# A change to a kernel

A Trainium2 kernel in raw Bass. Each change is traced through the code before it is run; then its result is given, and at the end why.

## The inputs

The reference program's inputs, by name, type and shape:

~~~text
x: float32 [625, 1024]
src: int32 [20000]
dst: int32 [20000]
edge_type_8: int32 [20000]
L0_gnn_W: float32 [1024, 1024]
L0_gnn_a: float32 [1, 2048]
L1_gnn_weight: float32 [8, 1024, 1024]
L1_gnn_root: float32 [1024, 1024]
L1_gnn_bias: float32 [1024]
L1_gnn_w_gate: float32 [2048, 1024]
L1_gnn_b_gate: float32 [1024]
~~~

## The kernel

This version passes the check below. Parts that the changes do not touch are left out, as marked.

~~~python
import concourse.bass as bass
from concourse import mybir
from contextlib import ExitStack
def gat_rgcn_kernel(nc, dst_cols, src_cols, type_cols, dst_units, xT, x, weights, a, bias, b_gate, counts_dram, out):
    f32 = mybir.dt.float32
    f32r = mybir.dt.float32r
    bf16 = mybir.dt.bfloat16
    f16 = mybir.dt.float16
    i32 = mybir.dt.int32
    i16 = mybir.dt.int16
    ALU = mybir.AluOpType
    ACT = mybir.ActivationFunctionType
    X = mybir.AxisListType.X
    ds = bass.ds
    N, D = x.shape
    P = 128
    KT = D // P
    NT = -(-N // P)
    NP = NT * P
    H2 = D // 2
    R = counts_dram.shape[0]
    EPS = 1e-5
    SLOPE = 0.1
    FLT_MAX = 3.4028234e38
    TILES = dst_cols.shape[1]
    BODY = 5
    SLOT = [0, 1, 2, 0, 3]
    SLOTS = 1 + max(SLOT)
    SLOT_BEFORE = [max(b for b in range(2 * BODY) if b < s + BODY and SLOT[b % BODY] == SLOT[s]) % BODY for s in range(BODY)]
    ALL_TILES = -(-TILES // BODY) * BODY
    SUB = 2
    UNITS = dst_units.shape[0]
    WIN = P // R
    WINDOWS = NP // WIN
    PER = P // WIN
    CODES = NT * R
    SPLIT = NP // 2
    NE = N + N % 2
    NCOL = [(0, 320), (320, NE - 320)]
    PART_A = H2 // P
    RING = 4
    STEPS = R + 1
    ITEMS = 1 + 2 * KT
    GB = 3
    SUMS = 2 * KT
    def rows(t):
        return P if t < NT - 1 else N - P * (NT - 1)
    C_dram = nc.dram_tensor("C_dram", (R, NT, P, NP), f32, kind="Internal").ap()
    ctx = ExitStack()
    with ctx:
        def sem(name):
            return ctx.enter_context(nc.semaphore(name))
        def sb(name, shape, dt, where=ctx):
            return where.enter_context(nc.sbuf_tensor(name, shape, dt))
        M_hi = [sb("M_hi0", [P, KT, NP], f32r)]
        M_lo = [sb("M_lo0", [P, KT, NP], f32r)]
        w_raw = [sb(f"w_raw{b}", [P, H2], f32) for b in range(RING)]
        w_hi = [sb(f"w_hi{b}", [P, H2], f32r) for b in range(RING)]
        w_lo = [sb(f"w_lo{b}", [P, H2], f32r) for b in range(RING)]
        ident_r = sb("ident", [P, P], f32r)
        ones_r = sb("ones_r", [P, P], f32r)
        eps_col = sb("eps_col", [P, 1], f32)
        alr = sb("alr", [P, 2 * NT], f32)
        rowsum = sb("rowsum", [P, NT], f32)
        mv = sb("mv", [P, NT, 2], f32)
        scale = [sb(f"scale{b}", [P, NT], f32) for b in range(2)]
        rstd = sb("rstd", [P, NT], f32)
        stats = sb("stats", [P, NT, 2, 6], f32)
        dots = sb("dots", [P, 4 * NT], f32)
        key = sb("key", [P, ALL_TILES], f32)
        table = sb("table", [P, NP], f16)
        ident = ident_r[:, :].bitcast(f32)
        ones = ones_r[:, :].bitcast(f32)
        with ExitStack() as first:
            xT_raw = sb("xT_raw", [P, KT, N], f32, first)
            iota_i = sb("iota_i", [P, NP], i32, first)
        M1 = sb("M1", [P, 2, KT, NP], f32r)
        M_lo.append(M1[:, 0, :, :])
        M_hi.append(M1[:, 1, :, :])
        h_parts = M1[:, :, :, :].rearrange("p s a b -> p s (a b)").rearrange("p s (l t n) -> p (s l) t n", l=2, t=NT)
        def h_part(low, half, t, p=P):
            return h_parts[0:p, 2 * half + low, t, :]
# ... lines 83 to 104 left out
                reach = sb("reach", [WINDOWS, 2, SUB * UNITS], f32, setup)
            att16 = sb("att16", [P, NT, NP], i16, early)
            hot = sb("hot", [P, SLOTS * NP], bf16, early)
            with ExitStack() as dotting:
                a_bc = sb("a_bc", [P, 2 * D], f32, dotting)
            al_bc = sb("al_bc", [P, NP], f32, early)
            tmp = [sb(f"tmp{b}", [P, NP], f32, early) for b in range(2)]
            diag = tmp[0]
        with ExitStack() as late:
            x1_hi = sb("x1_hi", [P, NT, D], f32r, late)
            x1_lo = sb("x1_lo", [P, NT, D], f32r, late)
            u = sb("u", [P, NT, D], f32, late)
            z = sb("z", [P, NT, D], f32, late)
            with ExitStack() as elu:
                gt = [sb(f"gt{b}", [P, D], f32, elu) for b in range(2)]
                et = [sb(f"et{b}", [P, D], f32, elu) for b in range(2)]
            with ExitStack() as agg:
                C_hi = sb("C_hi", [P, NT, NP], f32r, agg)
            xf = sb("xf", [P, NT, D], f32, late)
        g_parts = [m[:, :, :].rearrange("p a b -> p (a b)") for m in (M_hi[0], M_lo[0])]
        def last_w(low, k):
            return g_parts[low][:, k * H2:(k + 1) * H2]
        ps = ctx.enter_context(nc.psum_tensor("ps", [P, 8 * H2], f32))
        def bank(b, p=P, c0=0, c=H2):
            return ps[0:p, b * H2 + c0:b * H2 + c0 + c]
        def pair(b, p=P):
            return ps[0:p, 2 * b * H2:2 * (b + 1) * H2]
        def xw_bank(t):
            return t if t < NT - 1 else 7
        SUM_BANK = 7
        def turn_bank(j, part):
            return 6 if (j, part) == (NT - 1, 1) else 4
        def turn_blocks(part):
            return (0, PART_A) if part == 0 else (PART_A, NT)
        def hp_pair(t):
            return t % 4
        def x1T_pair(t):
            return 1 + t % 3
# ... lines 143 to 148 left out
        raw_here = [sem(f"raw_here{b}") for b in range(RING)]
        w_hi_done = sem("w_hi_done")
        w_lo_done = sem("w_lo_done")
        w_used = sem("w_used")
        pool_consts = sem("pool_consts")
        dve_step = sem("dve_step")
# ... lines 155 to 170 left out
        u_ready = sem("u_ready")
        u_drained = sem("u_drained")
# ... lines 173 to 197 left out
        g_ready = sem("g_ready")
        g_drained = sem("g_drained")
        scale_ready = sem("scale_ready")
        sum_hi_done = sem("sum_hi_done")
        uT_ready = sem("uT_ready")
        uT_hi_done = sem("uT_hi_done")
        uT_lo_done = sem("uT_lo_done")
        tanh_done = sem("tanh_done")
        xf_done = sem("xf_done")
        d_done = sem("d_done")
        var_done = sem("var_done")
        std2_done = sem("std2_done")
        y2_done = sem("y2_done")
        out_done = sem("out_done")
        SEG_Z = 2
        SEG_U = 4
        SEG_G = SEG_U + 2 * STEPS
        def chunk_rows(n, k):
            block = n // 2 if n < SEG_Z else STEPS + 2 if n < SEG_U else n // 2 - 1
            return block * D + k * P, (n % 2) * H2
        def used_before(n):
            return n * (KT - 1)
        def filled(n):
            return n * NT + NT
        def last_bank(t):
            return 5 + t if t < GB else t - GB
        EARLY = 2 * NT
        ALL = KT * NT
        SPREAD = 18
        def items(w):
            lo, hi = [EARLY + (ALL - EARLY) * v // SPREAD for v in (w, w + 1)] if w < SPREAD else (ALL, ALL)
            return [divmod(i, NT) for i in range(lo, hi)]
        SPLIT_AT = {RING: 0, RING + 1: 1, RING + 2: 3, RING + 3: 6}
        DRAIN_FROM = SPREAD - 2
        AL_W = DRAIN_FROM + NT
        E_W = [AL_W + 2, AL_W + 4, AL_W + 8, AL_W + 10, AL_W + 14]
        def mult_w(j):
            return max(E_W[j] + 3, PER * j + 13)
        def hp_w(j, t):
            return min(mult_w(j) + 3 + t, WINDOWS - 1)
        PE_ENGINE, DVE_ENGINE = mybir.EngineType.PE, mybir.EngineType.DVE
        def window_range(engine, w):
            why = "a count of tiles of the edge list, worked out above"
            _, lo_hi = nc.values_load_multi_w_load_instructions(
                lohi_row[0:1, w, :], engines=(engine,), min_val=0, max_val=ALL_TILES - BODY + 1, skip_runtime_bounds_check_because=why)
            return lo_hi
        block = ctx.enter_context(nc.Block())
        @block.sync
        def _(sp):
            def load_chunk(n, k, at=None, first=False):
                if not first:
                    sp.wait_ge(w_lo_done, 8 * n + k - RING + 1)
                r0, c0 = at or chunk_rows(n, k)
                sp.dma_start(w_raw[k % RING][:, :], weights[ds(r0, P), c0:c0 + H2]).then_inc(raw_here[k % RING], 16)
            def load_ahead(n, last=False):
                for k in range(KT):
                    if k < KT - RING:
                        load_chunk(n, k + RING)
                    elif not last:
                        load_chunk(n + 1, k + RING - KT)
            def flush(j):
                sp.wait_ge(window_copied, PER * (j + 1) + 1)
                for m in range(NT):
                    sp.dma_start(C_dram[:, m, :, j * P:(j + 1) * P].rearrange("r p n -> p r n"),
                                 Cst[j % 2][:, m, :, :].bitcast(f32)).then_inc(flushed[j], 16)
            def load_counts(i):
                sp.dma_start(C_hi[:, :, :].bitcast(f32), C_dram[ds(i, 1), :, :, :].rearrange("o m p n -> p (o m) n"))\
                  .then_inc(c_here, 16)
            sp.dma_start(units_i[:, :], dst_units).then_inc(edges_here, 16)
            sp.dma_start(ints[:, 0, :], dst_cols).then_inc(edges_here, 16)
            sp.dma_start(ints[:, 1, :], src_cols).then_inc(edges_here, 16)
            sp.dma_start(ints[:, 2, :], type_cols).then_inc(edges_here, 16)
            for k in range(KT):
                if k < RING:
                    load_chunk(0, k, first=True)
                sp.dma_start(xT_raw[:, k, :], xT[k * P:(k + 1) * P, :]).then_inc(xT_here[k], 16)
            sp.dma_start(a_bc[:, :], a[0, :].partition_broadcast(P)).then_inc(a_here, 16)
            load_ahead(0)
            load_ahead(1)
            for j in range(NT - 1):
                flush(j)
            for j in range(NT - 1):
                sp.wait_ge(flushed[j], 16 * NT)
            sp.wait_ge(turned, 2 * (NT - 1))
            for t in range(NT):
                even = P if t < NT - 1 else rows(t) // 16 * 16
                sp.dma_start(u[0:even, t, :], x[t * P:t * P + even, :]).then_inc(x_here[t], 16)
                if even < rows(t):
                    sp.dma_start(u[even:rows(t), t, :], x[t * P + even:N, :]).then_inc(x_here[t], 16)
            flush(NT - 1)
            sp.wait_ge(y_done, NT)
            sp.wait_ge(flushed[NT - 1], 16 * NT)
            load_counts(0)
            sp.wait_ge(turned, 2 * NT)
            for t in range(NT):
                sp.dma_start(z[:, t, :], b_gate.partition_broadcast(P)).then_inc(z_here, 16)
            load_ahead(SEG_Z)
            sp.wait_ge(x1T_ready, NT)
            sp.wait_ge(x1_lo_done, NT)
            for t in range(NT):
                sp.dma_start(u[:, t, :], bias.partition_broadcast(P)).then_inc(u_here, 16)
            load_ahead(SEG_Z + 1)
            def step_loads(i, last):
                for h in range(2):
                    n = 2 * i + SEG_U + h
                    for k in range(KT - RING):
                        load_chunk(n, k + RING, at=((i + 1) * D + (k + RING) * P, h * H2))
                    for k in range(RING):
                        load_chunk(n + 1, k, at=((i + 1 + h) * D + k * P, (1 - h) * H2))
                if not last:
                    sp.wait_ge(g_ready, ITEMS * (i + 1))
                    load_counts(i + 1)
            with sp.Fori(0, R // 2 - 1) as j:
                for s in range(2):
                    step_loads(2 * j + s, False)
            step_loads(R - 2, False)
            step_loads(R - 1, True)
            for n in range(SEG_U + 2 * R, SEG_G + 2):
                load_ahead(n, last=n == SEG_G + 1)
            for t in range(NT - 1):
                sp.wait_ge(y2_done, t + 1)
                sp.dma_start(out[t * P:(t + 1) * P, :], u[:, t, :]).then_inc(out_done, 16)
            sp.wait_ge(y2_done, NT)
            even = rows(NT - 1) // 16 * 16
            for r0, r1 in ((0, even), (even, rows(NT - 1))):
                sp.dma_start(out[P * (NT - 1) + r0:P * (NT - 1) + r1, :], u[r0:r1, NT - 1, :]).then_inc(out_done, 16)
            sp.wait_ge(out_done, 16 * (NT + 1))
        @block.gpsimd
        def _(pool):
            pool.iota(iota_i[:, :], pattern=[[1, CODES], [P // 2, WIN]], base=0, channel_multiplier=0).then_inc(pool_consts, 1)
            pool.iota(part_col[:, :], pattern=[[0, 1]], base=0, channel_multiplier=1,
                      allow_small_or_imprecise_dtypes=True).then_inc(pool_consts, 1)
            pool.iota(iota_s[:, :], pattern=[[1, P]], base=0, channel_multiplier=0,
                      allow_small_or_imprecise_dtypes=True).then_inc(pool_consts, 1)
            pool.iota(iota_up[:, :, :], pattern=[[1, SUB], [SUB, UNITS]], base=1, channel_multiplier=0,
                      allow_small_or_imprecise_dtypes=True).then_inc(pool_consts, 1)
            pool.iota(iota_down[:, :, :], pattern=[[-1, SUB], [-SUB, UNITS]], base=1000, channel_multiplier=0,
                      allow_small_or_imprecise_dtypes=True).then_inc(pool_consts, 1)
            pool.iota(iota_body[:, :], pattern=[[BODY, ALL_TILES // BODY]], base=0, channel_multiplier=0,
                      allow_small_or_imprecise_dtypes=True).then_inc(pool_consts, 1)
            def split_chunk(n, k):
                pool.wait_ge(w_hi_done, 8 * n + k + 1)
                pool.tensor_tensor(w_lo[k % RING][:, :], w_raw[k % RING][:, :], w_hi[k % RING][:, :].bitcast(f32),
                                   ALU.subtract).then_inc(w_lo_done, 1)
            def last_chunk(k):
                pool.wait_ge(w_hi_done, 8 * (SEG_G + 1) + k + 1)
                pool.tensor_tensor(last_w(1, k), w_raw[k % RING][:, :], last_w(0, k).bitcast(f32),
                                   ALU.subtract).then_inc(w_lo_done, 1)
            def minus_x(t):
                r = slice(0, rows(t))
                pool.wait_ge(tanh_done, t + 1)
                pool.wait_ge(xf_done, t + 1)
                pool.tensor_tensor(u[r, t, :], u[r, t, :], xf[r, t, :], ALU.subtract).then_inc(d_done, 1)
            def split_ahead(n, last=False):
                for k in range(KT):
                    if k < KT - RING:
                        split_chunk(n, k + RING)
                    elif not last:
                        split_chunk(n + 1, k + RING - KT)
            pool.wait_ge(window_counted, WINDOWS)
            for k in range(RING):
                split_chunk(SEG_Z, k)
            for t in range(NT):
                pool.wait_ge(x1_hi_done, t + 1)
                pool.tensor_tensor(x1_lo[0:rows(t), t, :], u[0:rows(t), t, :], x1_hi[0:rows(t), t, :].bitcast(f32),
                                   ALU.subtract).then_inc(x1_lo_done, 1)
            split_ahead(SEG_Z)
            split_ahead(SEG_Z + 1)
            with pool.Fori(0, R // 2) as j:
                for half in range(4):
                    split_ahead(4 * j + SEG_U + half)
            split_ahead(SEG_U + 2 * R)
            pool.wait_ge(g_drained, ITEMS + ITEMS * R)
            for k in range(KT):
                split_chunk(SEG_U + 2 * R + 1 + (k + RING) // KT, (k + RING) % KT)
                if k < NT:
                    r = slice(0, rows(k))
                    pool.tensor_tensor(xf[r, k, :], x1_hi[r, k, :].bitcast(f32), x1_lo[r, k, :].bitcast(f32), ALU.add)\
                        .then_inc(xf_done, 1)
            for k in range(KT):
                if k < RING:
                    split_chunk(SEG_G, k + RING)
                else:
                    last_chunk(k - RING)
                if k >= KT - NT:
                    minus_x(k - KT + NT)
            for k in range(RING, KT):
                last_chunk(k)
        @block.scalar
        def _(act):
            act.sem_inc(window_copied, 1)
            def split_chunk(n, k, first=False):
                act.wait_ge(raw_here[k % RING], 32 * n + 16 * (k // RING) + 16)
                if not first:
                    m, j = (n, k - RING) if k >= RING else (n - 1, k + KT - RING)
                    if j == KT - 1:
                        act.wait_ge(u_ready, filled(m))
                    else:
                        act.wait_ge(w_used, used_before(m) + j + 1)
                nc.scalar.copy(w_hi[k % RING][:, :], w_raw[k % RING][:, :]).then_inc(w_hi_done, 1)
            def split_ahead(n, last=False):
                for k in range(KT):
                    if k < KT - RING:
                        split_chunk(n, k + RING)
                    elif not last:
                        split_chunk(n + 1, k + RING - KT)
            for k in range(KT):
                if k < RING:
                    split_chunk(0, k, first=True)
                act.wait_ge(xT_here[k], 16)
                nc.scalar.copy(M_hi[0][:, k, 0:N], xT_raw[:, k, :]).then_inc(xT_hi_done, 1)
            for k in range(RING):
                split_chunk(0, k + RING)
            def copy_h(half, t):
                act.wait_ge(u_ready, NT * half + t + 1)
                nc.scalar.copy(h_part(0, half, t, rows(t)), bank(xw_bank(t), rows(t))).then_inc(h_hi_done, 1)
            for t in range(NT):
                copy_h(0, t)
            for k in range(RING):
                split_chunk(1, k)
            def copy_window(w):
                j, v = divmod(w, PER)
                act.wait_ge(window_counted, w + 1)
                if v == 0 and j >= 2:
                    act.wait_ge(flushed[j - 2], 16 * NT)
                    act.wait_ge(turned, 2 * (j - 1))
                nc.scalar.copy(Cst[j % 2][:, :, :, v * WIN:(v + 1) * WIN].rearrange("p m r d -> p (m r) d")
                               .rearrange("p (b q) d -> p b q d", b=2),
                               ps[:, 5 * H2:7 * H2].rearrange("p (b n) -> p b n", b=2)[:, :, 0:SPLIT]
                               .rearrange("p b (q d) -> p b q d", d=WIN)).then_inc(window_copied, 1)
            def copy_turned(j, part):
                m0, m1 = turn_blocks(part)
                act.wait_ge(turned, 2 * j + part + 1)
                nc.scalar.copy(att16[:, j, m0 * P:m1 * P], bank(turn_bank(j, part), c=(m1 - m0) * P)).then_inc(turned_read, 1)
            def add_ar(j):
                act.wait_ge(al_copied, 1)
                if j >= 2:
                    act.wait_ge(attT_lo_done, j - 1)
                nc.scalar.activation(tmp[j % 2][:, :], al_bc[:, :], ACT.Identity, bias=alr[:, NT + j:NT + j + 1])\
                  .then_inc(sum_done, 1)
            def exp_e(j):
                act.wait_ge(leaky_done, j + 1)
                nc.scalar.activation(tmp[j % 2][:, :], tmp[j % 2][:, :], ACT.Exp, scale=-1.0).then_inc(exp_done, 1)
            def att_high(j):
                act.wait_ge(att_done, j + 1)
                nc.scalar.copy(M_hi[0][:, j, :], tmp[j % 2][:, :]).then_inc(attT_hi_done, 1)
            for w in range(WINDOWS):
# ... lines 445 to 472 left out
            def exp_relu(t):
                act.wait_ge(hp_ready, t + 1)
                if t == 0:
                    act.wait_ge(rowsum_done, 1)
                if t >= 2:
                    act.wait_ge(y_done, t - 1)
                s = rowsum[0:rows(t), t:t + 1]
                nc.scalar.activation(et[t % 2][0:rows(t), :], pair(hp_pair(t), rows(t)), ACT.Exp, scale=s).then_inc(elu_exp, 1)
                nc.scalar.activation(gt[t % 2][0:rows(t), :], pair(hp_pair(t), rows(t)), ACT.Relu, scale=s).then_inc(hp_read, 1)
            def std(t0, t1):
                act.wait_ge(y_done, t1)
                nc.scalar.activation(rstd[:, t0:t1], mv[:, t0:t1, 1], ACT.Sqrt, bias=eps_col[:, :]).then_inc(std_done, 1)
            def x1T_high(t):
                act.wait_ge(x1T_ready, t + 1)
                nc.scalar.copy(M_hi[0][:, :, t * P:t * P + rows(t)],
                               pair(x1T_pair(t)).rearrange("p (k n) -> p k n", k=KT)[:, :, 0:rows(t)]).then_inc(x1T_hi_done, 1)
# ... lines 489 to 499 left out
            for t in range(NT):
                nc.scalar.copy(x1_hi[0:rows(t), t, :], u[0:rows(t), t, :]).then_inc(x1_hi_done, 1)
            split_ahead(SEG_Z)
            split_ahead(SEG_Z + 1)
            def sums_high(i, odd, half):
                for e in range(half * SUMS // 2, (half + 1) * SUMS // 2):
                    c0, cn = NCOL[e % 2]
                    act.wait_ge(g_ready, ITEMS * i + e + 2)
                    nc.scalar.copy(M_hi[1 - odd][:, e // 2, c0:c0 + cn], bank(5 + (e + 1) % GB, c=cn)).then_inc(sum_hi_done, 1)
            def step_work(i, odd):
                for half in range(2):
                    split_ahead(2 * i + SEG_U + half)
                    sums_high(i, odd, half)
            with act.Fori(0, R // 2) as j:
                for s in range(2):
                    step_work(2 * j + s, s)
            def last_chunk(k):
                act.wait_ge(raw_here[k % RING], 32 * (SEG_G + 1) + 16 * (k // RING) + 16)
                if k == 0:
                    act.wait_ge(u_ready, filled(SEG_G - 1))
                nc.scalar.copy(last_w(0, k), w_raw[k % RING][:, :]).then_inc(w_hi_done, 1)
            def turned_u(t, kh):
                act.wait_ge(uT_ready, kh * NT + t + 1)
                nc.scalar.copy(M_hi[1][:, 4 * kh:4 * kh + 4, t * P:t * P + rows(t)],
                               bank(5 + (kh * NT + t) % GB).rearrange("p (k n) -> p k n", k=4)[:, :, 0:rows(t)])\
                  .then_inc(uT_hi_done, 1)
            split_ahead(SEG_U + 2 * R)
            for kh in range(2):
                n = SEG_G - 1 + kh
                split_chunk(n, RING)
                for t in range(GB):
                    turned_u(t, kh)
                split_chunk(n, RING + 1)
                for t in range(GB, NT):
                    turned_u(t, kh)
                for k in range(RING + 2, KT):
                    split_chunk(n, k)
                if kh == 0:
                    for k in range(RING):
                        split_chunk(n + 1, k)
            for k in range(KT):
                last_chunk(k)
                if k < NT:
                    act.wait_ge(uT_lo_done, 2 * NT)
                    nc.scalar.activation(u[0:rows(k), k, :], u[0:rows(k), k, :], ACT.Tanh).then_inc(tanh_done, 1)
            for t in range(NT):
                act.wait_ge(var_done, t + 1)
                nc.scalar.activation(rstd[0:rows(t), t:t + 1], mv[0:rows(t), t, 1:2], ACT.Sqrt,
                                     bias=eps_col[0:rows(t), :]).then_inc(std2_done, 1)
        @block.vector
        def _(dve):
            steps = [0]
            def step(ins):
                steps[0] += 1
                ins.then_inc(dve_step, 1)
                dve.wait_ge(dve_step, steps[0])
            v = nc.vector
            dve.sem_inc(u_drained, NT)
# ... lines 558 to 597 left out
            step(v.tensor_scalar(lohi[:, 5:6], lohi[:, 5:6], float(BODY), float(1 - BODY), ALU.mult, ALU.add))
            v.tensor_tensor(lohi[:, 7:8], lohi[:, 5:6], lohi[:, 6:7], ALU.add).then_inc(lohi_done, 1)
            def split_low(n, k):
                dve.wait_ge(w_hi_done, 8 * n + k + 1)
                v.tensor_tensor(w_lo[k % RING][:, :], w_raw[k % RING][:, :], w_hi[k % RING][:, :].bitcast(f32),
                                ALU.subtract).then_inc(w_lo_done, 1)
            def one_hots(t0, t1):
                n = t1 - t0
                v.tensor_tensor(oh_s[:, t0 * P:t1 * P].rearrange("p (t s) -> p t s", s=P),
                                iota_s[:, :].unsqueeze(1).broadcast_to([P, n, P]),
                                src_h[:, t0:t1].unsqueeze(2).broadcast_to([P, n, P]), ALU.is_equal).then_inc(oh_done, 1)
# ... lines 609 to 637 left out
            def leaky(j):
                dve.wait_ge(sum_done, j + 1)
                v.scalar_tensor_tensor(tmp[j % 2][:, :], tmp[j % 2][:, :], SLOPE, tmp[j % 2][:, :], ALU.mult, ALU.max)\
                 .then_inc(leaky_done, 1)
            def att_mult(j):
                dve.wait_ge(exp_done, j + 1)
                dve.wait_ge(turned_read, 2 * j + 2)
                v.scalar_tensor_tensor(tmp[j % 2][:, :], tmp[j % 2][:, :], FLT_MAX, att16[:, j, :], ALU.min, ALU.mult)\
                 .then_inc(att_done, 1)
            def att_low(j):
                dve.wait_ge(attT_hi_done, j + 1)
                v.tensor_tensor(M_lo[0][:, j, :], tmp[j % 2][:, :], M_hi[0][:, j, :].bitcast(f32), ALU.subtract)\
                 .then_inc(attT_lo_done, 1)
# ... lines 651 to 699 left out
            def normalize(t0, t1, batch):
                dve.wait_ge(std_done, batch)
                step(v.reciprocal(rstd[:, t0:t1], rstd[:, t0:t1]))
                for t in range(t0, t1):
                    r = slice(0, rows(t))
                    v.tensor_scalar(u[r, t, :], u[r, t, :], mv[r, t, 0:1], rstd[r, t:t + 1], ALU.subtract, ALU.mult)\
                     .then_inc(x1_done, 1)
            def x1T_low(t):
                dve.wait_ge(x1T_hi_done, t + 1)
                v.tensor_tensor(M_lo[0][:, :, t * P:t * P + rows(t)],
                                pair(x1T_pair(t)).rearrange("p (k n) -> p k n", k=KT)[:, :, 0:rows(t)],
                                M_hi[0][:, :, t * P:t * P + rows(t)].bitcast(f32), ALU.subtract).then_inc(x1T_lo_done, 1)
# ... lines 712 to 723 left out
            for half in range(2):
                for t in range(NT):
                    r, c = slice(0, rows(t)), slice(half * H2, (half + 1) * H2)
                    dve.wait_ge(u_ready, NT * (SEG_Z + half) + t + 1)
                    v.tensor_tensor(z[r, t, c], bank(t, rows(t)), z[r, t, c], ALU.add).then_inc(u_drained, 1)
            dve.wait_ge(u_here, 16 * NT)
            def add_u(i, odd, half, t):
                r = slice(0, rows(t))
                if t == 0 and half == 0 and not (isinstance(i, int) and i == 0):
                    dve.wait_ge(scale_ready, i + 1)
                dve.wait_ge(u_ready, 2 * NT * i + NT * (SEG_U + half) + t + 1)
                v.scalar_tensor_tensor(u[r, t, half * H2:(half + 1) * H2], bank(t, rows(t)), scale[odd][r, t:t + 1],
                                       u[r, t, half * H2:(half + 1) * H2], ALU.mult, ALU.add).then_inc(u_drained, 1)
            def invert(i, odd):
                dve.wait_ge(g_ready, ITEMS * i + 1)
                v.tensor_scalar(scale[1 - odd][:, :], bank(5, c=2 * NT).rearrange("p (t c) -> p t c", c=2)[:, :, 0],
                                1.0, None, ALU.max).then_inc(g_drained, 1)
                dve.wait_ge(g_drained, ITEMS * (i + 1) + 1)
                v.reciprocal(scale[1 - odd][:, :], scale[1 - odd][:, :]).then_inc(scale_ready, 1)
            def sum_low(i, odd, e):
                c0, cn = NCOL[e % 2]
                dve.wait_ge(sum_hi_done, SUMS * i + e + 1)
                v.tensor_tensor(M_lo[1 - odd][:, e // 2, c0:c0 + cn], bank(5 + (e + 1) % GB, c=cn),
                                M_hi[1 - odd][:, e // 2, c0:c0 + cn].bitcast(f32), ALU.subtract).then_inc(g_drained, 1)
            def step_work(i, odd):
                for half in range(2):
                    add_u(i, odd, half, 0)
                    if half == 0:
                        invert(i, odd)
                    for n in range(SUMS // 2):
                        sum_low(i, odd, half * SUMS // 2 + n)
                        if n < NT - 1:
                            add_u(i, odd, half, n + 1)
# ... lines 757 to 760 left out
            for half in range(2):
                for t in range(NT):
                    add_u(R, 0, half, t)
                for t in range(NT):
                    it = half * NT + t
                    dve.wait_ge(uT_hi_done, it + 1)
                    v.tensor_tensor(M_lo[1][:, 4 * half:4 * half + 4, t * P:t * P + rows(t)],
                                    bank(5 + it % GB).rearrange("p (k n) -> p k n", k=4)[:, :, 0:rows(t)],
                                    M_hi[1][:, 4 * half:4 * half + 4, t * P:t * P + rows(t)].bitcast(f32), ALU.subtract)\
                        .then_inc(uT_lo_done, 1)
            def gate(t, half, from_bank):
                r, c = slice(0, rows(t)), slice(half * H2, (half + 1) * H2)
                dve.wait_ge(u_ready, NT * (SEG_G + half) + t + 1)
                v.tensor_tensor(z[r, t, c], bank(from_bank, rows(t)), z[r, t, c], ALU.add).then_inc(u_drained, 1)
                dve.wait_ge(u_drained, NT * (SEG_G + half) + t + 1 + NT)
                dve.wait_ge(d_done, t + 1)
                step(v.tensor_tensor(z[r, t, c], z[r, t, c], u[r, t, c], ALU.mult))
                step(v.scalar_tensor_tensor(u[r, t, c], xf[r, t, c], 2.0, z[r, t, c], ALU.mult, ALU.add))
                step(v.bn_stats(stats[r, t, half, :], u[r, t, c]))
            for t in range(NT):
                gate(t, 0, t)
            for t in range(NT):
                r = slice(0, rows(t))
                gate(t, 1, last_bank(t))
                v.bn_aggr(mv[r, t, :], stats[r, t, :, :]).then_inc(var_done, 1)
                dve.wait_ge(std2_done, t + 1)
                step(v.reciprocal(rstd[r, t:t + 1], rstd[r, t:t + 1]))
                v.tensor_scalar(u[r, t, :], u[r, t, :], mv[r, t, 0:1], rstd[r, t:t + 1], ALU.subtract, ALU.mult)\
                    .then_inc(y2_done, 1)
        @block.tensor
        def _(pe):
            mm = nc.tensor.matmul
            for s in range(BODY):
                if SLOT_BEFORE[s] >= s:
                    pe.sem_inc(counted[SLOT_BEFORE[s]], 1)
            pe.wait_ge(units_diag_done, 1)
            for c in range(2):
                last = mm(ps[0:WINDOWS, (4 + c) * H2:(4 + c) * H2 + SUB * UNITS], ones[0:UNITS, 0:WINDOWS],
# ... lines 799 to 805 left out
            def product_item(k, t, lhs_hi, lhs_lo, opens, closes_, to=None):
                c = slice(t * P, t * P + rows(t))
                o = bank(t if to is None else to, rows(t))
                mm(o, lhs_hi[:, k, c], w_hi[k % RING][:, :], start=opens, stop=False)
                mm(o, lhs_lo[:, k, c], w_hi[k % RING][:, :], start=False, stop=False)
                last = mm(o, lhs_hi[:, k, c], w_lo[k % RING][:, :], start=False, stop=closes_)
                if closes_:
                    last.then_inc(u_ready, 1)
                elif t == NT - 1:
                    last.then_inc(w_used, 1)
            def xw_item(half, k, t):
                if t == 0:
                    pe.wait_ge(w_lo_done, 8 * half + k + 1)
                    if half == 0:
                        pe.wait_ge(xT_lo_done, k + 1)
                if k == 0:
                    pe.wait_ge(u_drained, NT * half + t + 1)
                product_item(k, t, M_hi[0], M_lo[0], k == 0, k == KT - 1, to=xw_bank(t))
            for i in range(ALL):
# ... lines 825 to 838 left out
            def att_h(t, d, half):
                c, k = slice(t * P, t * P + rows(t)), slice(0, rows(d))
                o = bank(2 * hp_pair(t) + half, rows(t))
                mm(o, M_hi[0][k, d, c], h_parts[k, 2 * half, d, :], start=d == 0, stop=False)
                mm(o, M_lo[0][k, d, c], h_parts[k, 2 * half, d, :], start=False, stop=False)
                return mm(o, M_hi[0][k, d, c], h_parts[k, 2 * half + 1, d, :], start=False, stop=d == NT - 1)
            def row_sums(d):
                k = slice(0, rows(d))
                for t in range(NT):
                    for m, att in enumerate((M_hi[0], M_lo[0])):
                        last = mm(bank(SUM_BANK, c0=2 * t, c=2), att[k, d, t * P:(t + 1) * P], ones_r[k, 0:2],
                                  start=d == 0 and t == 0 and m == 0, stop=d == NT - 1, skip_group_check=True)
                if d == NT - 1:
                    last.then_inc(sums_ready, 1)
# ... lines 853 to 896 left out
            E = NT - 1
# ... lines 898 to 927 left out
            def product(n, lhs_hi, lhs_lo, before, open_=True, close=True, sums_before=None):
                for k in range(KT):
                    pe.wait_ge(w_lo_done, 8 * n + k + 1)
                    if sums_before is not None:
                        pe.wait_ge(g_drained, sums_before + 1 + 2 * (k + 1))
                    for t in range(NT):
                        if k == 0 and open_ and before is not None:
                            pe.wait_ge(u_drained, before + t + 1)
                        product_item(k, t, lhs_hi, lhs_lo, open_ and k == 0, close and k == KT - 1)
# ... lines 937 to 949 left out
            def aggregate(i, half):
# ... lines 951 to 958 left out
                for e in range(half * SUMS // 2, (half + 1) * SUMS // 2):
# ... lines 960 to 962 left out
                    if e + 1 >= GB:
                        pe.wait_ge(g_drained, ITEMS * (i + 1) + e + 2 - GB)
                    for m in range(NT):
                        r = slice(0, rows(m))
# ... lines 967 to 969 left out
            def step_work(i, odd):
                for half in range(2):
                    n = 2 * i + SEG_U + half
                    product(n, M_hi[odd], M_lo[odd], 2 * NT * i + NT * (SEG_U + half),
                            sums_before=ITEMS * i if half == 0 else None)
                    aggregate(i, half)
            with pe.Fori(0, R // 2) as j:
                for s in range(2):
                    step_work(2 * j + s, s)
            def turn_u(t, kh):
                it = kh * NT + t
                pe.wait_ge(u_drained, NT * (SEG_G - 2 + kh) + t + 1 + NT)
                if it >= GB:
                    pe.wait_ge(uT_lo_done, it - GB + 1)
                for k in range(4):
                    last = nc.tensor.transpose(bank(5 + it % GB, c0=k * P, c=rows(t)),
# ... lines 986 to 990 left out
            for kh, m in ((0, 0), (1, 1)):
                n = SEG_G - 1 + kh
                for k in range(KT):
                    pe.wait_ge(w_lo_done, 8 * n + k + 1)
                    if kh == 1 and k % 4 == 0:
                        pe.wait_ge(uT_lo_done, NT + NT * (k // 4))
                    for t in range(NT):
                        if k == 0:
                            pe.wait_ge(u_drained, NT * n + t + 1)
                        product_item(k, t, M_hi[m], M_lo[m], k == 0, k == KT - 1)
                    if k < 2:
                        for t in range(GB) if k == 0 else range(GB, NT):
                            turn_u(t, kh)
            for t in range(NT):
                if t >= GB:
                    pe.wait_ge(u_drained, NT * SEG_G + t - GB + 1 + NT)
                c, o = slice(t * P, t * P + rows(t)), bank(last_bank(t), rows(t))
                for k in range(KT):
                    if t == 0:
                        pe.wait_ge(w_lo_done, 8 * (SEG_G + 1) + k + 1)
                    mm(o, M_hi[1][:, k, c], last_w(0, k), start=k == 0, stop=False)
                    mm(o, M_lo[1][:, k, c], last_w(0, k), start=False, stop=False)
                    last = mm(o, M_hi[1][:, k, c], last_w(1, k), start=False, stop=k == KT - 1)
                last.then_inc(u_ready, 1)
def kernel(**inputs):
    import numpy as np
    import concourse.bacc as bacc
    from concourse import mybir
    from concourse.bass_utils import run_bass_kernel_spmd
    x = np.ascontiguousarray(inputs["x"])
    n, d = x.shape
    relations = inputs["L1_gnn_weight"].shape[0]
    edges = inputs["dst"].shape[0]
    tiles = 2 * -(-edges // 256)
    far = 1 << 20
    def padded(v, fill):
        row = np.full((tiles * 128,), fill, np.int32)
        row[:edges] = v
        return row
    dst = padded(inputs["dst"], far)
    w_gate = np.asarray(inputs["L1_gnn_w_gate"])
    arrays = {
        "dst_cols": np.ascontiguousarray(dst.reshape(tiles, 128).T),
        "src_cols": np.ascontiguousarray(padded(inputs["src"], 0).reshape(tiles, 128).T),
        "type_cols": np.ascontiguousarray(padded(inputs["edge_type_8"], 0).reshape(tiles, 128).T),
        "dst_units": dst.reshape(tiles // 2, 256),
        "xT": np.ascontiguousarray(x.T),
        "x": x,
        "weights": np.concatenate([np.asarray(inputs["L0_gnn_W"]), np.asarray(inputs["L1_gnn_root"]),
                                   np.asarray(inputs["L1_gnn_weight"]).reshape(relations * d, d), w_gate]),
        "a": np.ascontiguousarray(inputs["L0_gnn_a"]),
        "bias": np.ascontiguousarray(inputs["L1_gnn_bias"]),
        "b_gate": np.ascontiguousarray(inputs["L1_gnn_b_gate"]),
    }
    nc = bacc.Bacc("TRN2", target_bir_lowering=False, num_devices=1)
    args = [nc.dram_tensor(name, v.shape, mybir.dt.from_np(v.dtype), kind="ExternalInput").ap() for name, v in arrays.items()]
    counts = nc.dram_tensor("counts_dram", (relations, -(-n // 128), 128, 128 * -(-n // 128)), mybir.dt.int16, kind="Internal").ap()
    out = nc.dram_tensor("out", (n, d), mybir.dt.float32, kind="ExternalOutput").ap()
    gat_rgcn_kernel(nc, *args, counts, out)
    return run_bass_kernel_spmd(nc, [arrays], core_ids=[0]).results[0]["out"]
~~~

## The check

Each version is built for the chip and then run in the instruction-level simulator with its race detector on. The run must end, and the outputs must be finite and agree with the reference within bounds. A version can fail by a data race, a semaphore race, a deadlock, NaN or inf, wrong values, a read of memory that it has not written, or a refusal by the build. The simulator fills memory that was never written with NaN and refuses most reads of bytes that still belong to an earlier tile.

## Change 1, to the kernel above

~~~diff
--- before.py
+++ after.py
@@ -66,6 +66,9 @@
         scale = [sb(f"scale{b}", [P, NT], f32) for b in range(2)]
         rstd = sb("rstd", [P, NT], f32)
         stats = sb("stats", [P, NT, 2, 6], f32)
+        h_sum = sb("h_sum", [P, NT, 2], f32)
+        h_sq = sb("h_sq", [P, NT], f32)
+        h_neg_mean = sb("h_neg_mean", [P, NT], f32)
         dots = sb("dots", [P, 4 * NT], f32)
         key = sb("key", [P, ALL_TILES], f32)
         table = sb("table", [P, NP], f16)
@@ -111,19 +114,24 @@
             tmp = [sb(f"tmp{b}", [P, NP], f32, early) for b in range(2)]
             diag = tmp[0]
         with ExitStack() as late:
-            x1_hi = sb("x1_hi", [P, NT, D], f32r, late)
-            x1_lo = sb("x1_lo", [P, NT, D], f32r, late)
-            u = sb("u", [P, NT, D], f32, late)
-            z = sb("z", [P, NT, D], f32, late)
+            with ExitStack() as agg:
+                C_hi = sb("C_hi", [P, NT, NP], f32r, agg)
+                space = sb("space", [P, NT * (D - NP)], f32, agg)
+                x1_lo = sb("x1_lo", [P, NT, D], f32r, agg)
             with ExitStack() as elu:
                 gt = [sb(f"gt{b}", [P, D], f32, elu) for b in range(2)]
                 et = [sb(f"et{b}", [P, D], f32, elu) for b in range(2)]
-            with ExitStack() as agg:
-                C_hi = sb("C_hi", [P, NT, NP], f32r, agg)
             xf = sb("xf", [P, NT, D], f32, late)
+            last_raw = [sb(f"last_raw{k}", [P, H2], f32, late) for k in range(RING)]
+            space2 = sb("space2", [P, NT * D - RING * H2], f32, late)
+            u = sb("u", [P, NT, D], f32, late)
+            z = sb("z", [P, NT, D], f32, late)
+            x1_hi = sb("x1_hi", [P, NT, D], f32r, late)
         g_parts = [m[:, :, :].rearrange("p a b -> p (a b)") for m in (M_hi[0], M_lo[0])]
         def last_w(low, k):
             return g_parts[low][:, k * H2:(k + 1) * H2]
+        def raw_of_last(k):
+            return (last_raw[k] if k < RING else w_raw[k % RING])[:, :]
         ps = ctx.enter_context(nc.psum_tensor("ps", [P, 8 * H2], f32))
         def bank(b, p=P, c0=0, c=H2):
             return ps[0:p, b * H2 + c0:b * H2 + c0 + c]
@@ -204,7 +212,11 @@
         uT_lo_done = sem("uT_lo_done")
         tanh_done = sem("tanh_done")
         xf_done = sem("xf_done")
-        d_done = sem("d_done")
+        last_here = [sem(f"last_here{k}") for k in range(KT)]
+        last_hi_done = sem("last_hi_done")
+        last_lo_done = sem("last_lo_done")
+        h_mean_done = sem("h_mean_done")
+        h_sq_done = sem("h_sq_done")
         var_done = sem("var_done")
         std2_done = sem("std2_done")
         y2_done = sem("y2_done")
@@ -222,6 +234,7 @@
         def last_bank(t):
             return 5 + t if t < GB else t - GB
         EARLY = 2 * NT
+        Q = H2 // 2
         ALL = KT * NT
         SPREAD = 18
         def items(w):
@@ -312,8 +325,14 @@
                     step_loads(2 * j + s, False)
             step_loads(R - 2, False)
             step_loads(R - 1, True)
-            for n in range(SEG_U + 2 * R, SEG_G + 2):
-                load_ahead(n, last=n == SEG_G + 1)
+            for n in range(SEG_U + 2 * R, SEG_G + 1):
+                load_ahead(n, last=n == SEG_G)
+            sp.wait_ge(xf_done, NT)
+            for k in range(KT):
+                if k >= RING:
+                    sp.wait_ge(w_lo_done, 8 * SEG_G + k + 1)
+                r0, c0 = chunk_rows(SEG_G + 1, k)
+                sp.dma_start(raw_of_last(k), weights[ds(r0, P), c0:c0 + H2]).then_inc(last_here[k], 16)
             for t in range(NT - 1):
                 sp.wait_ge(y2_done, t + 1)
                 sp.dma_start(out[t * P:(t + 1) * P, :], u[:, t, :]).then_inc(out_done, 16)
@@ -340,14 +359,9 @@
                 pool.tensor_tensor(w_lo[k % RING][:, :], w_raw[k % RING][:, :], w_hi[k % RING][:, :].bitcast(f32),
                                    ALU.subtract).then_inc(w_lo_done, 1)
             def last_chunk(k):
-                pool.wait_ge(w_hi_done, 8 * (SEG_G + 1) + k + 1)
-                pool.tensor_tensor(last_w(1, k), w_raw[k % RING][:, :], last_w(0, k).bitcast(f32),
-                                   ALU.subtract).then_inc(w_lo_done, 1)
-            def minus_x(t):
-                r = slice(0, rows(t))
-                pool.wait_ge(tanh_done, t + 1)
-                pool.wait_ge(xf_done, t + 1)
-                pool.tensor_tensor(u[r, t, :], u[r, t, :], xf[r, t, :], ALU.subtract).then_inc(d_done, 1)
+                pool.wait_ge(last_hi_done, k + 1)
+                pool.tensor_tensor(last_w(1, k), raw_of_last(k), last_w(0, k).bitcast(f32),
+                                   ALU.subtract).then_inc(last_lo_done, 1)
             def split_ahead(n, last=False):
                 for k in range(KT):
                     if k < KT - RING:
@@ -374,14 +388,15 @@
                     r = slice(0, rows(k))
                     pool.tensor_tensor(xf[r, k, :], x1_hi[r, k, :].bitcast(f32), x1_lo[r, k, :].bitcast(f32), ALU.add)\
                         .then_inc(xf_done, 1)
-            for k in range(KT):
-                if k < RING:
-                    split_chunk(SEG_G, k + RING)
-                else:
-                    last_chunk(k - RING)
-                if k >= KT - NT:
-                    minus_x(k - KT + NT)
-            for k in range(RING, KT):
+            split_chunk(SEG_G, RING)
+            last_chunk(0)
+            split_chunk(SEG_G, RING + 1)
+            last_chunk(1)
+            split_chunk(SEG_G, RING + 2)
+            last_chunk(2)
+            last_chunk(3)
+            split_chunk(SEG_G, RING + 3)
+            for k in range(4, KT):
                 last_chunk(k)
         @block.scalar
         def _(act):
@@ -514,38 +529,58 @@
                 for s in range(2):
                     step_work(2 * j + s, s)
             def last_chunk(k):
-                act.wait_ge(raw_here[k % RING], 32 * (SEG_G + 1) + 16 * (k // RING) + 16)
+                act.wait_ge(last_here[k], 16)
                 if k == 0:
                     act.wait_ge(u_ready, filled(SEG_G - 1))
-                nc.scalar.copy(last_w(0, k), w_raw[k % RING][:, :]).then_inc(w_hi_done, 1)
+                nc.scalar.copy(last_w(0, k), raw_of_last(k)).then_inc(last_hi_done, 1)
+            def tanh(t):
+                nc.scalar.activation(u[0:rows(t), t, :], u[0:rows(t), t, :], ACT.Tanh).then_inc(tanh_done, 1)
             def turned_u(t, kh):
                 act.wait_ge(uT_ready, kh * NT + t + 1)
                 nc.scalar.copy(M_hi[1][:, 4 * kh:4 * kh + 4, t * P:t * P + rows(t)],
                                bank(5 + (kh * NT + t) % GB).rearrange("p (k n) -> p k n", k=4)[:, :, 0:rows(t)])\
                   .then_inc(uT_hi_done, 1)
             split_ahead(SEG_U + 2 * R)
-            for kh in range(2):
-                n = SEG_G - 1 + kh
-                split_chunk(n, RING)
-                for t in range(GB):
-                    turned_u(t, kh)
-                split_chunk(n, RING + 1)
-                for t in range(GB, NT):
-                    turned_u(t, kh)
-                for k in range(RING + 2, KT):
-                    split_chunk(n, k)
-                if kh == 0:
-                    for k in range(RING):
-                        split_chunk(n + 1, k)
-            for k in range(KT):
+            split_chunk(SEG_G - 1, RING)
+            for t in range(GB):
+                turned_u(t, 0)
+            split_chunk(SEG_G - 1, RING + 1)
+            for t in range(GB, NT):
+                turned_u(t, 0)
+            for k in range(RING + 2, KT):
+                split_chunk(SEG_G - 1, k)
+            for k in range(RING + 1):
+                split_chunk(SEG_G, k)
+            for t in range(GB):
+                turned_u(t, 1)
+            last_chunk(0)
+            split_chunk(SEG_G, RING + 1)
+            for t in range(GB, NT):
+                turned_u(t, 1)
+            last_chunk(1)
+            tanh(0)
+            tanh(1)
+            split_chunk(SEG_G, RING + 2)
+            last_chunk(2)
+            tanh(2)
+            last_chunk(3)
+            tanh(3)
+            split_chunk(SEG_G, RING + 3)
+            last_chunk(4)
+            tanh(4)
+            for k in range(5, KT):
                 last_chunk(k)
-                if k < NT:
-                    act.wait_ge(uT_lo_done, 2 * NT)
-                    nc.scalar.activation(u[0:rows(k), k, :], u[0:rows(k), k, :], ACT.Tanh).then_inc(tanh_done, 1)
-            for t in range(NT):
-                act.wait_ge(var_done, t + 1)
-                nc.scalar.activation(rstd[0:rows(t), t:t + 1], mv[0:rows(t), t, 1:2], ACT.Sqrt,
-                                     bias=eps_col[0:rows(t), :]).then_inc(std2_done, 1)
+            for t in range(NT - 1):
+                r = slice(0, rows(t))
+                act.wait_ge(h_mean_done, t + 1)
+                nc.scalar.activation(z[r, t, :], u[r, t, :], ACT.Square, bias=h_neg_mean[r, t:t + 1],
+                                     accum_out=h_sq[r, t:t + 1]).then_inc(h_sq_done, 1)
+                act.wait_ge(h_sq_done, t + 1)
+                nc.scalar.activation(rstd[r, t:t + 1], h_sq[r, t:t + 1], ACT.Sqrt, bias=eps_col[r, :], scale=1.0 / D)\
+                  .then_inc(std2_done, 1)
+            r = slice(0, rows(NT - 1))
+            act.wait_ge(var_done, 1)
+            nc.scalar.activation(rstd[r, NT - 1:NT], mv[r, NT - 1, 1:2], ACT.Sqrt, bias=eps_col[r, :]).then_inc(std2_done, 1)
         @block.vector
         def _(dve):
             steps = [0]
@@ -768,25 +803,52 @@
                                     bank(5 + it % GB).rearrange("p (k n) -> p k n", k=4)[:, :, 0:rows(t)],
                                     M_hi[1][:, 4 * half:4 * half + 4, t * P:t * P + rows(t)].bitcast(f32), ALU.subtract)\
                         .then_inc(uT_lo_done, 1)
+            def gate_rest(t):
+                r = slice(0, rows(t))
+                dve.wait_ge(tanh_done, t + 1)
+                dve.wait_ge(xf_done, t + 1)
+                step(v.tensor_tensor(u[r, t, :], u[r, t, :], xf[r, t, :], ALU.subtract))
+                step(v.tensor_tensor(z[r, t, :], z[r, t, :], u[r, t, :], ALU.mult))
+                step(v.scalar_tensor_tensor(z[r, t, :], xf[r, t, :], 2.0, z[r, t, :], ALU.mult, ALU.add))
             def gate(t, half, from_bank):
                 r, c = slice(0, rows(t)), slice(half * H2, (half + 1) * H2)
                 dve.wait_ge(u_ready, NT * (SEG_G + half) + t + 1)
-                v.tensor_tensor(z[r, t, c], bank(from_bank, rows(t)), z[r, t, c], ALU.add).then_inc(u_drained, 1)
+                v.tensor_tensor(u[r, t, c], bank(from_bank, rows(t)), u[r, t, c], ALU.mult).then_inc(u_drained, 1)
                 dve.wait_ge(u_drained, NT * (SEG_G + half) + t + 1 + NT)
-                dve.wait_ge(d_done, t + 1)
-                step(v.tensor_tensor(z[r, t, c], z[r, t, c], u[r, t, c], ALU.mult))
-                step(v.scalar_tensor_tensor(u[r, t, c], xf[r, t, c], 2.0, z[r, t, c], ALU.mult, ALU.add))
-                step(v.bn_stats(stats[r, t, half, :], u[r, t, c]))
+                step(v.scalar_tensor_tensor(u[r, t, c], u[r, t, c], 1.0, z[r, t, c], ALU.mult, ALU.add,
+                                            accum_out=h_sum[r, t, half:half + 1]))
+            quarters = stats[:, 0:2, :, :].rearrange("p a b s -> p (a b) s")
+            def gate_quarter(q, from_bank):
+                t = NT - 1
+                r, c = slice(0, rows(t)), slice(q * Q, (q + 1) * Q)
+                at = NT * SEG_G + NT if q < 2 else NT * SEG_G + 2 * NT + q - 2
+                dve.wait_ge(u_ready, at)
+                step(v.tensor_tensor(u[r, t, c], bank(from_bank, rows(t), c0=q % 2 * Q, c=Q), u[r, t, c], ALU.mult))
+                step(v.tensor_tensor(u[r, t, c], u[r, t, c], z[r, t, c], ALU.add))
+                step(v.bn_stats(quarters[r, q, :], u[r, t, c]))
+            def normalized(t, mean, op):
+                r = slice(0, rows(t))
+                dve.wait_ge(std2_done, t + 1)
+                step(v.reciprocal(rstd[r, t:t + 1], rstd[r, t:t + 1]))
+                v.tensor_scalar(u[r, t, :], u[r, t, :], mean, rstd[r, t:t + 1], op, ALU.mult).then_inc(y2_done, 1)
             for t in range(NT):
+                gate_rest(t)
+            for t in range(NT - 1):
                 gate(t, 0, t)
-            for t in range(NT):
+            for q in range(2):
+                gate_quarter(q, NT - 1)
+            dve.sem_inc(u_drained, 1)
+            for t in range(NT - 1):
                 r = slice(0, rows(t))
                 gate(t, 1, last_bank(t))
-                v.bn_aggr(mv[r, t, :], stats[r, t, :, :]).then_inc(var_done, 1)
-                dve.wait_ge(std2_done, t + 1)
-                step(v.reciprocal(rstd[r, t:t + 1], rstd[r, t:t + 1]))
-                v.tensor_scalar(u[r, t, :], u[r, t, :], mv[r, t, 0:1], rstd[r, t:t + 1], ALU.subtract, ALU.mult)\
-                    .then_inc(y2_done, 1)
+                v.tensor_scalar(h_neg_mean[r, t:t + 1], h_sum[r, t, 1:2], h_sum[r, t, 0:1], -1.0 / D, ALU.add, ALU.mult)\
+                 .then_inc(h_mean_done, 1)
+                normalized(t, h_neg_mean[r, t:t + 1], ALU.add)
+            r = slice(0, rows(NT - 1))
+            for q in range(2, 4):
+                gate_quarter(q, last_bank(NT - 1))
+            v.bn_aggr(mv[r, NT - 1, :], quarters[r, :, :]).then_inc(var_done, 1)
+            normalized(NT - 1, mv[r, NT - 1, 0:1], ALU.subtract)
         @block.tensor
         def _(pe):
             mm = nc.tensor.matmul
@@ -1004,14 +1066,17 @@
             for t in range(NT):
                 if t >= GB:
                     pe.wait_ge(u_drained, NT * SEG_G + t - GB + 1 + NT)
-                c, o = slice(t * P, t * P + rows(t)), bank(last_bank(t), rows(t))
-                for k in range(KT):
-                    if t == 0:
-                        pe.wait_ge(w_lo_done, 8 * (SEG_G + 1) + k + 1)
-                    mm(o, M_hi[1][:, k, c], last_w(0, k), start=k == 0, stop=False)
-                    mm(o, M_lo[1][:, k, c], last_w(0, k), start=False, stop=False)
-                    last = mm(o, M_hi[1][:, k, c], last_w(1, k), start=False, stop=k == KT - 1)
-                last.then_inc(u_ready, 1)
+                c = slice(t * P, t * P + rows(t))
+                pieces = [(0, H2)] if t < NT - 1 else [(0, Q), (Q, H2)]
+                for f0, f1 in pieces:
+                    o = bank(last_bank(t), rows(t), c0=f0, c=f1 - f0)
+                    for k in range(KT):
+                        if t == 0:
+                            pe.wait_ge(last_lo_done, k + 1)
+                        mm(o, M_hi[1][:, k, c], last_w(0, k)[:, f0:f1], start=k == 0, stop=False)
+                        mm(o, M_lo[1][:, k, c], last_w(0, k)[:, f0:f1], start=False, stop=False)
+                        last = mm(o, M_hi[1][:, k, c], last_w(1, k)[:, f0:f1], start=False, stop=k == KT - 1)
+                    last.then_inc(u_ready, 1)
 def kernel(**inputs):
     import numpy as np
     import concourse.bacc as bacc
~~~

### Trace

1. Hunks in order.
 - Small tiles `h_sum`, `h_sq`, `h_neg_mean` are added.
 - The `late` layout is permuted. `C_hi`, `space` and `x1_lo` come first and are overlaid by `gt`/`et`, then by `xf`, `last_raw` and `space2`. `u`, `z` and `x1_hi` follow.
 - `d_done` goes. `last_here`, `last_hi_done`, `last_lo_done`, `h_mean_done` and `h_sq_done` come. `Q` is H2/2.
 - SP loads the last eight weight chunks through `raw_of_last`.
 - Pool loses `minus_x` and interleaves `split_chunk` with `last_chunk`.
 - ScalarE reorders its tail, drops the tanh wait on `uT_lo_done`, and adds Square with `accum_out`.
 - VectorE gets `gate_rest`, a new `gate`, `gate_quarter` and `normalized`.
 - TensorE splits the final product of t=4 into two column pieces of one bank.

2. Sizes. `8 * n + k` and `kh` over 4 blocks give KT=8, D=1024, H2=512. `NCOL` at 320 and banks 0..4 fit NT=5, NP=640. `C_hi` is 12800 bytes, `space` 5*384*4=7680, and `x1_lo` 20480, so `agg` takes 40960. In the overlay, `xf` is 20480, `last_raw` 4*2048=8192 and `space2` 20480-8192=12288, again 40960. `u` stays at offset 40960 and `z` at 61440; `x1_hi` moves from 0 to 81920. The peak stays 102400. Growth is 80 bytes before padding. The full total cannot be formed because lines 83 to 104 are left out.

3. Does the swap put `gt`/`et` (now offsets 0 to 16384) on live early data? `exp_relu` writes them after `hp_ready`, while `flush(NT - 1)` may still be reading `Cst[0]`. The printed ScalarE lines show no wait on `flushed[NT - 1]` there. The place of `Cst` and parts of the ScalarE order are left out, so this stays open and carries little weight.

4. Is the `x1_lo` overlay safe? SP waits `xf_done, NT` before it fills `last_raw`. Pool's additions read `x1_lo` and increment `xf_done`. Pool first waited `g_drained, ITEMS + ITEMS * R`, which follows the aggregates' products. `xf` over `C_hi` has the same guard. Both close.

5. The reload of `w_raw`. For k=4..7 SP waits `w_lo_done, 8 * SEG_G + k + 1`. With k=4 that is chunk (SEG_G,4), the last user of slot 0; with k=7 it is (SEG_G,7). Pool's subtraction also follows ScalarE's read through `w_hi_done`. `load_ahead(SEG_G, last=True)` loads only chunks 4..7, so no chunk of SEG_G+1 is loaded twice. Closed.

6. Can the tails deadlock? ScalarE runs split 4, L0, split 5, L1, split 6, L2, L3, split 7, L4..L7. Pool runs the same sequence. L0 needs `last_here[0]`, hence `xf_done` 5 and Pool's split (SEG_G,0), which ScalarE supplied earlier. Split 5 needs `w_used` from TensorE's k=1, which needs only chunk (SEG_G,1). Turned blocks 3 and 4 follow, so TensorE's k=4 wait on `uT_lo_done` 10 can be met. L4 needs only split 4 on Pool. No cycle is found.

7. Do the last weights overwrite operands in use? `last_w` lies in `M_hi[0]` and `M_lo[0]`, last read by product SEG_G-1. ScalarE's k=0 waits `u_ready, filled(SEG_G - 1)`, and Pool follows `last_hi_done`. TensorE's t=0 waits `last_lo_done, k + 1`. Closed.

8. Does tanh overwrite `u` too early without its old wait? `turned_u(4, 1)` waits `uT_ready` 10. That is the last transpose reading `u`, and the Trainium skill's TensorE page says matmuls complete in program order. `tanh(0)` comes after it. The removed `uT_lo_done` wait covered VectorE's PSUM reads, and TensorE itself waits 10 at k=4. Closed.

9. Counts, taking SEG_G=22 for R=8. After product 21, `u_drained` is 5+110=115. `gate(0,0)` makes 116 and waits 110+1+5=116. Gates 0..3 reach 119, and `dve.sem_inc(u_drained, 1)` makes 120. `gate(0,1)` makes 121 and waits 115+1+5=121. TensorE's t=3 needs 116 and t=4 needs 117. `u_ready` is 115 after product 22, 119 after the four whole last tiles, then 120 and 121 for the pieces. The quarters wait 115, 115, 120, 121. The numbers match.

10. Values. The old result is (bank+z)*(tanh(u)-x)+2x. `gate_rest` forms d in `u` and z*d+2x in `z`; `gate` adds bank*d. These are equal. `h_sum` halves feed `h_neg_mean` = -sum/D. Square sums the squared deviations, and Sqrt uses scale 1/D plus eps. `quarters` is [P,4,6] from `stats[:, 0:2]`, and each quarter is written before `bn_aggr`. Square overwrites `z` only after `h_mean_done`, past VectorE's reads of that t. `gate_rest` waits both `tanh_done` and `xf_done`. Each VectorE instruction reads at most one PSUM tensor. No fault.

11. The split bank. `last_bank(4)` is 1. TensorE writes piece 0 to bank 1, columns 0..255, and its last matmul makes `u_ready` 120. The loop `for f0, f1 in pieces` goes straight to piece 1, columns 256..511 of bank 1, with no wait between. Does piece 1 lose piece 0? Its `start=k == 0` clears bits over the bank, not data, so the values survive.

12. Is VectorE kept off bank 1 meanwhile? `gate_quarter(2, last_bank(NT - 1))` waits `u_ready` 120 and reads `bank(..., c0=0, c=Q)`. That is bank 1 on partitions 0..rows(4)-1, the quadrants being written by 24 matmuls of piece 1. Only quarter 3 waits 121. Nothing holds TensorE until quarter 2 is read, and nothing holds quarter 2 until piece 1 ends. Disjoint columns do not help: the skill's PSUM page says a TensorE write and a VectorE read in one bank and quadrant collide at any addresses, and software must guard by bank.

13. Could the earlier whole-tile gates always delay VectorE past piece 1? `gate(3,1)` and `normalized(3)` come first, but they impose no semaphore edge with piece 1. Any delay is timing alone. Quarters 0 and 1 read bank 4 after product 22 is complete and are safe.

14. Ranking. The unordered PSUM access of bank 1 is established by the printed lines. The possible overlay race of step 3 is unproved and would be of the same class. Deadlock, space and values look sound. The doubt is whether the detector flags disjoint columns of one bank. The forecast is a race reported as a PSUM bank conflict, between piece 1 of t=4 and quarter 2's read.

Verdict before the run: it fails with a data race (chance of passing: 32 in 100).

### Result

The version failed with a data race.

~~~text
PsumBankConflict: PSUM bank conflict (core 0): DVE READ(ps) and the earlier PE WRITE(ps) both use PSUM bank 1, partitions 0-31, and nothing orders them: the earlier instruction is PE instruction #5450 and engine DVE is only synchronized with PE instructions through #5426.
Prior Instruction I-10071 :  PE Matmult out=[dt.float32@ps_set+768:[[4096, 113], [1, 256]]] in=[dt.float32r@M_lo0_set+3840:[[5120, 128], [1, 256]], dt.float32r@M1_set+10112:[[10240, 128], [1, 113]]] start_tensor_calc=False stop_tensor_calc=True tile_size=(128, 128) tile_position=(0, 0)  update:S[u_ready]++1
Current Instruction I-4603 : DVE TensorTensor wait:S[u_ready]>=120 out=[dt.float32@u_set+4608:[[5120, 113], [1, 256]]] in=[dt.float32@ps_set+512:[[4096, 113], [1, 256]], dt.float32@u_set+4608:[[5120, 113], [1, 256]]] op=AluOpType.mult  update:S[dve_step]++1
~~~

## Trying a fix

Step 12 found it: quarter 2, `I-4603`, waits only `u_ready` 120 and reads bank 1, while piece 1, `I-10071` (PE #5450), writes that bank at `ps_set+768`; synchronization reaches #5426 only. Piece 1 needs another drained bank: bank 2, free at `u_drained` 118.

~~~diff
--- before.py
+++ after.py
@@ -847,5 +847,5 @@
             r = slice(0, rows(NT - 1))
             for q in range(2, 4):
-                gate_quarter(q, last_bank(NT - 1))
+                gate_quarter(q, last_bank(NT - 1) + q - 2)
             v.bn_aggr(mv[r, NT - 1, :], quarters[r, :, :]).then_inc(var_done, 1)
             normalized(NT - 1, mv[r, NT - 1, 0:1], ALU.subtract)
@@ -1069,6 +1069,8 @@
                 c = slice(t * P, t * P + rows(t))
                 pieces = [(0, H2)] if t < NT - 1 else [(0, Q), (Q, H2)]
-                for f0, f1 in pieces:
-                    o = bank(last_bank(t), rows(t), c0=f0, c=f1 - f0)
+                for piece, (f0, f1) in enumerate(pieces):
+                    if piece:
+                        pe.wait_ge(u_drained, NT * SEG_G + t - GB + 1 + NT + piece)
+                    o = bank(last_bank(t) + piece, rows(t), c0=f0, c=f1 - f0)
                     for k in range(KT):
                         if t == 0:
~~~

Piece 0 and quarter 2 keep bank 1; piece 1 and quarter 3 use bank 2. The added wait is for 118, which `gate(2, 0)` supplies after reading bank 2, and that gate needs only product 22, so no cycle arises. Quarter 3 still waits 121. No space is added and no semaphore total changes. The remaining risk is a fault hidden behind this one: the new statistics, or the overlay that step 3 left open. Chance of passing: 86 in 100.

The patched version passed the check.

The run confirms that the patch cures the reported fault: quarter 2 may still overlap piece 1, now in separate banks; the patched version was not run on a chip. It costs piece 1 a wait for 118. The first try's "Piece 1 needs another drained bank" is too strong: holding quarter 2 until 121 would also order them, without that overlap. Its "that gate needs only product 22" is false: every `gate_rest` comes first on VectorE, with its waits on `tanh_done` and `xf_done`.

## Why change 1 failed

The rule is that two engines must not meet in one PSUM bank and quadrant, even at disjoint columns. It comes from the checker's message and the Trainium skill's PSUM page. On a chip, overlap in time raises `PSUM_COLLISION` and can return wrong data.

Before the change, one count covered all of tile 4, and `gate(t, 1, last_bank(t))` read only after it.

The trace in hindsight. The forecast was right. Steps 11 and 12 decided it, and both hold.

Step 14's doubt about disjoint columns is settled: the checker flags them. The overlay question of step 3 rested on left-out lines. The patched version keeps that layout, and the simulator reported nothing there. Step 6's "needs only chunk (SEG_G,1)" is too strong: before its k=1, TensorE also issues `turn_u` for blocks 0 to 2 of `kh` 1, with their waits on `u_drained` and `uT_lo_done`. The runs reported no deadlock there. Step 4 leans on the partly left out `aggregate`, and step 8 on the left-out end of `turn_u`, where `uT_ready` is likely raised.

To carry over. When one PSUM tile's product is split into column pieces signalled separately, check that the piece still being written lies in another bank or quadrant than the piece being read, or that a wait orders the two. Where a piece moves to another bank, check too that the new bank's earlier reader has been waited for.
